# A change to a kernel

A Trainium2 kernel in raw Bass. Each change is traced through the code before it is run; then its result is given, and at the end why.

## The inputs

From the reference program:

~~~python
kernel_name = 'mk_flamingo_gated_d4_seqx_r8_30cc56'
~~~

The reference program's inputs, by name, type and shape:

~~~text
x: float32 [16, 64, 128]
ctx_1024: float32 [16, 64, 128]
fside_Bx16xSxS2_0: float32 [16, 16, 64, 64]
fside_SxS2_0: float32 [64, 64]
mask_BxS2_bf0: bool [16, 64]
mask_BxS_bf1: bool [16, 64]
g_xattn: float32 [4]
g_ffn: float32 [4]
L0_xattn_Wq: float32 [128, 128]
L0_xattn_bq: float32 [128]
L0_xattn_Wk: float32 [128, 128]
L0_xattn_bk: float32 [128]
L0_xattn_Wv: float32 [128, 128]
L0_xattn_bv: float32 [128]
L0_xattn_Wo: float32 [128, 128]
L0_xattn_bo: float32 [128]
L0_ffn_shared_up: float32 [512, 128]
L0_ffn_shared_gate: float32 [512, 128]
L0_ffn_shared_down: float32 [128, 512]
L0_ffn_routed_up: float32 [7, 512, 128]
L0_ffn_routed_gate: float32 [7, 512, 128]
L0_ffn_routed_down: float32 [7, 128, 512]
L0_ffn_router_w: float32 [7, 128]
L1_xattn_Wq: float32 [128, 128]
L1_xattn_bq: float32 [128]
L1_xattn_Wk: float32 [128, 128]
L1_xattn_bk: float32 [128]
L1_xattn_Wv: float32 [128, 128]
L1_xattn_bv: float32 [128]
L1_xattn_Wo: float32 [128, 128]
L1_xattn_bo: float32 [128]
L1_ffn_gate_w: float32 [16, 128]
L1_ffn_expert_bias: float32 [16]
L1_ffn_w1: float32 [16, 64, 128]
L1_ffn_b1: float32 [16, 64]
L1_ffn_w2: float32 [16, 128, 64]
L1_ffn_b2: float32 [16, 128]
L1_ffn_w3: float32 [16, 64, 128]
L1_ffn_b3: float32 [16, 64]
L1_ffn_sw1: float32 [128, 128]
L1_ffn_sb1: float32 [128]
L1_ffn_sw2: float32 [128, 128]
L1_ffn_sb2: float32 [128]
L1_ffn_sw3: float32 [128, 128]
L1_ffn_sb3: float32 [128]
L2_xattn_W_q: float32 [128, 128]
L2_xattn_b_q: float32 [128]
L2_xattn_W_k: float32 [128, 128]
L2_xattn_b_k: float32 [128]
L2_xattn_W_v: float32 [128, 128]
L2_xattn_b_v: float32 [128]
L2_xattn_W_o: float32 [128, 128]
L2_xattn_b_o: float32 [128]
L2_ffn_gate_w: float32 [16, 128]
L2_ffn_gate_b: float32 [16]
L2_ffn_We1: float32 [16, 128, 64]
L2_ffn_be1: float32 [16, 64]
L2_ffn_We2: float32 [16, 64, 128]
L2_ffn_be2: float32 [16, 128]
L2_ffn_We3: float32 [16, 128, 64]
L2_ffn_be3: float32 [16, 64]
L2_ffn_ws1: float32 [128, 128]
L2_ffn_bs1: float32 [128]
L2_ffn_ws2: float32 [128, 128]
L2_ffn_bs2: float32 [128]
L2_ffn_ws3: float32 [128, 128]
L2_ffn_bs3: float32 [128]
L3_xattn_W_q: float32 [128, 128]
L3_xattn_W_k: float32 [128, 128]
L3_xattn_W_v: float32 [128, 128]
L3_xattn_W_o: float32 [128, 128]
L3_ffn_W_router: float32 [8, 128]
L3_ffn_b_router: float32 [8]
L3_ffn_experts_inter: float32 [8, 128, 512]
L3_ffn_experts_out: float32 [8, 512, 128]
~~~

## The kernel

This version passes the check below. Parts that the changes do not touch are left out, as marked.

~~~python
from contextlib import ExitStack
import concourse.bass as bass
from concourse import mybir
ALU = mybir.AluOpType
ACT = mybir.ActivationFunctionType
AX_X = mybir.AxisListType.X
F32 = mybir.dt.float32
F16 = mybir.dt.float16
U8 = mybir.dt.uint8
P = 128
B, S, D = 16, 64, 128
HEADS, HD = 16, 8
LAYERS = 4
TILES = B * S // P
HALF = 512
HP = HEADS // 2
SCALE = HD ** -0.5
EPS = 1e-5
NEG = -1e30
CAPACITY = 160
EXPERTS = [7, 16, 16, 8]
ROUTER_AT = [0, 7, 23, 39]
CHUNKS = [32, 9, 9, 32]
PER_EXPERT = [4, 9, 9, 4]
MATS = [3, 3, 3, 2]
UNITS = [2 * c for c in CHUNKS]
UNIT_AT = [sum(UNITS[:l]) for l in range(LAYERS + 1)]
FFN_COLS = [CHUNKS[l] * MATS[l] * P for l in range(LAYERS)]
GRAIN = 768
AW_COLS = 18 * P
AW_FIRST = 6 * P
COMB = 17
SUMS = [16, 2, 2, 16]
LAST_FIRST = [59, 16, 16, 59]
COUNT_AT = 12
ROUTER_FIRST = 6
SUM_AT = [sum(SUMS[:l]) for l in range(LAYERS + 1)]
GRAINS = []
for _l in range(LAYERS):
    for _c in range(0, FFN_COLS[_l], GRAIN):
        GRAINS.append((_l, _c, min(GRAIN, FFN_COLS[_l] - _c)))
GRAIN_AT = [next(n for n, g in enumerate(GRAINS) if g[0] == l) for l in range(LAYERS)]
GRAIN_LATE = GRAIN_AT[3] + 5
def unit(l, u):
    if l in (0, 3):
        k = PER_EXPERT[l]
        e, t, place = u // (2 * k), u // k % 2, u % k
        return k * e + place, t, e, place
    return u // 2, u % 2, 0, u // 2
def mat(l, m):
    return m if l == 0 else 2 + 4 * l + m
def bc_last(ap, n):
    return ap.unsqueeze(len(ap.shape)).broadcast_to(list(ap.shape) + [n])
def bc_mid(ap, n):
    return ap.unsqueeze(1).broadcast_to([ap.shape[0], n, ap.shape[1]])
def build(nc, a):
    ctx = ExitStack()
    with ctx:
        def sb(name, shape, dt=F32):
            return ctx.enter_context(nc.sbuf_tensor(name, shape, dt))
        def sem(name):
            return ctx.enter_context(nc.semaphore(name))
        bank = [ctx.enter_context(nc.psum_tensor(f"bank{i}", [P, 512], F32)) for i in range(8)]
        X = sb("X", [P, TILES, D])
        XN = sb("XN", [P, TILES // 2, D])
        xT = sb("xT", [P, 2, B * S], F16)
        QZ = sb("QZ", [P, 2, 2, B * S], F16)
        KT = sb("KT", [P, 2, B * S], F16)
        KM = sb("KM", [P, 2, HD, B * S], F16)
        VH = sb("VH", [P, B, HP, 2, HD + 1], F16)
        VL = sb("VL", [P, B, HP, 2, HD + 1], F16)
        CT = sb("CT", [P, 2, B, 2, S], F16)
        AW = sb("AW", [P, 2, 18, P], F16)
        WA = sb("WA", [P, 2, FFN_COLS[0]], F16)
        WB = sb("WB", [P, 2, FFN_COLS[1]], F16)
        stage = sb("stage", [P, 2, GRAIN])
        CB = sb("CB", [P, 4, B * S])
        work = sb("work", [P, 4096])
        ident = sb("ident", [P, P])
        before = sb("before", [P, P], F16)
        ones16 = sb("ones16", [P, P], F16)
        ones8 = sb("ones8", [P, TILES])
        expo = sb("expo", [P, TILES])
        cols = sb("cols", [P, 50])
        rope = sb("rope", [P, 2, S])
        BO = sb("BO", [P, LAYERS, D])
        TG = sb("TG", [P, 8])
        RW = sb("RW", [P, 2, 47], F16)
        rw32 = sb("rw32", [P, 47])
        RB = sb("RB", [P, 40])
        SXS = sb("SXS", [P, S])
# ... lines 92 to 94 left out
        QM = sb("QM", [P, TILES])
        B2 = sb("B2", [COMB, 2, D])
        REV = sb("REV", [P, HEADS])
        bn = sb("bn", [P, TILES, 6])
        mv = sb("mv", [P, TILES, 2])
        veps = sb("veps", [P, TILES])
        rstd = sb("rstd", [P, TILES])
        top = sb("top", [P, 2, HEADS])
        rden = sb("rden", [P, 2, HEADS])
        ON = [sb(f"ON{i}", [P, D]) for i in range(2)]
        OT = sb("OT", [P, 2, P], F16)
# ... lines 106 to 110 left out
        BIAS = CB[:, 0:2, :].rearrange("p i (h k) -> p i h k", h=HEADS)
        prob = [work[:, 0:1024], work[:, 1024:2048]]
        PT = [[work[:, at:at + 512].bitcast(F16) for at in (lo, lo + 512)] for lo in (2048, 3072)]
# ... lines 114 to 116 left out
        hl = work[:, 3072:4096].bitcast(F16).rearrange("p (s n) -> p s n", s=4)
        raw = WB[:, :, :].rearrange("p a n -> p (a n)").bitcast(F32)
        comb_dram = nc.dram_tensor("comb_scratch", [2, COMB, B * S], F32, kind="Internal").ap()
        names = """first_in consts_in rw_in aw0_in aw_in ctx_in x_in fside_in0 fside_in1 stage_in0 stage_in1 km_in km_zero
        comb_out comb_in0 comb_in1 comb_in2 comb_in3 out_done
        ident_made consts_made tanh_made q_zero aw_hi aw_lo ctx_hi ctx_lo rw_hi rw_lo
        dve_step pool_step split_hi split_lo bias_ready
        var_ready rstd_ready xn_ready xn_turned xh_ready xl_ready
        k_proj k_rot k_hi k_lo v_proj v_hi v_lo q_proj q_rot q_hi q_lo
        scores shifted probs pt_turned pt_hi pt_lo pv o_norm o_turned ot_hi ot_lo y_done x_attn
        logits copied exp_in exp_out counts_in counts comb_ready comb_turned combT_ready
        gate_done up_done silu_done h32_done hh_done hl_done down_done sum_done sum_read x_out""".split()
        s = {n: sem(n) for n in names}
        def aw(i, hl):
            return AW[:, hl, i, :]
        def weight(l, chunk, m, hl):
            at = (chunk * MATS[l] + m) * P
            return (WA if l in (0, 3) else WB)[:, hl, at:at + P]
        def grain_of(l, chunk):
            return GRAIN_AT[l] + ((chunk + 1) * MATS[l] * P - 1) // GRAIN + 1
        def turn_bank(n, t):
            return bank[(4 if n == 2 else 6) + t]
        block = ctx.enter_context(nc.Block())
        @block.sync
        def _(sp):
# ... lines 142 to 144 left out
            for dst, src in ((cols[:, :], a["cols"]), (rope[:, :, :], a["rope"]),
                             (TG[:, :], a["gates"].partition_broadcast(P))):
                sp.dma_start(dst, src).then_inc(s["first_in"], 16)
            sp.dma_start(raw[:, AW_FIRST:AW_COLS], a["attn_w"][:, AW_FIRST:AW_COLS]).then_inc(s["aw_in"], 16)
            sp.dma_start(rw32[:, :], a["router_w"]).then_inc(s["rw_in"], 16)
# ... lines 150 to 155 left out
            ):
                sp.dma_start(dst, src).then_inc(s["consts_in"], 16)
            def load_grain(n):
                l, c, w = GRAINS[n]
                if n >= 2:
                    sp.wait_ge(s["split_lo"], n - 1)
                sp.dma_start(stage[:, n % 2, 0:w], a[f"ffn_w{l}"][:, c:c + w]).then_inc(s[f"stage_in{n % 2}"], 16)
            def place_keys(l):
                sp.wait_ge(s["k_lo"], 2 * l + 2)
                if l == 0:
                    sp.wait_ge(s["km_zero"], 2)
                else:
                    sp.wait_ge(s["scores"], TILES * l)
                for j in range(HD):
                    for r in (0, S):
                        lo = r + HD * j
                        sp.dma_start(KM[lo:lo + HD, :, j, :], KT[lo:lo + HD, :, :]).then_inc(s["km_in"], 16)
            def load_fside(p):
                if p >= 2:
                    sp.wait_ge(s["shifted"], TILES + p - 1)
                sp.dma_start(BIAS[:, p % 2, :, :].rearrange("p h k -> p (h k)"),
                             a["fside"][p]).then_inc(s[f"fside_in{p % 2}"], 16)
            def spread_comb(l):
                sp.wait_ge(s["combT_ready"], l)
                sp.dma_start(comb_dram[l - 1], combT[:, :]).then_inc(s["comb_out"], 16)
                sp.wait_ge(s["comb_out"], 16 * l)
                for j in range(8):
                    if j >= 4:
                        sp.wait_ge(s["h32_done"], UNIT_AT[l] + 2 * (j - 4 + 1) + 2)
                    for e in range(2):
                        sp.dma_start(CB[S * e:S * e + S, j % 4, :],
                                     comb_dram[l - 1, 1 + 2 * j + e].partition_broadcast(S)
                                     ).then_inc(s[f"comb_in{j % 4}"], 16)
            for n in range(2):
                load_grain(n)
            place_keys(0)
            for n in range(2, GRAIN_AT[2]):
                load_grain(n)
            load_fside(0)
            load_fside(1)
            place_keys(1)
            for n in range(GRAIN_AT[2], GRAIN_AT[2] + 2):
                load_grain(n)
            for p in range(2, TILES):
                load_fside(p)
            place_keys(2)
            spread_comb(1)
            for n in range(GRAIN_AT[2] + 2, GRAIN_LATE + 2):
                load_grain(n)
            place_keys(3)
            spread_comb(2)
            for n in range(GRAIN_LATE + 2, len(GRAINS)):
                load_grain(n)
            for t in range(2):
                sp.wait_ge(s["sum_read"], SUM_AT[4] - 1 + t)
                sp.dma_start(a["out"].rearrange("(t p) d -> p t d", p=P)[:, 4 * t:4 * t + 4, :],
                             X[:, 4 * t:4 * t + 4, :]).then_inc(s["out_done"], 16)
            sp.wait_ge(s["out_done"], 32)
        @block.gpsimd
        def _(pool):
            steps = [0]
            def step(ins):
                steps[0] += 1
                ins.then_inc(s["pool_step"], 1)
            def settle():
                pool.wait_ge(s["pool_step"], steps[0])
            def link(ins):
                step(ins)
                settle()
            link(pool.memset(ident[:, :], 0.0))
            link(pool.memset(before[:, :], 1.0))
            link(pool.memset(expo[:, :], -0.5))
            pool.affine_select(out=ident[:, :], in_=ident[:, :], compare_op=ALU.not_equal, fill=1.0, base=0,
                               pattern=[[-1, P]], channel_multiplier=1).then_inc(s["ident_made"], 1)
            pool.wait_ge(s["ident_made"], 1)
            pool.memset(QZ[:, :, :, :].rearrange("p r h n -> p (r h n)").bitcast(F32), 0.0).then_inc(s["q_zero"], 1)
            pool.wait_ge(s["q_zero"], 1)
            for hl_ in range(2):
                pool.memset(KM[:, hl_, :, :].rearrange("p j n -> p (j n)").bitcast(F32), 0.0
                            ).then_inc(s["km_zero"], 1)
                pool.wait_ge(s["km_zero"], hl_ + 1)
            for v in (VH, VL):
                link(pool.memset(v[:, :, :, :, :].rearrange("p b h e d -> p (b h e d)"), 0.0))
            for e in range(2):
                link(pool.memset(VH[S * e:S * e + S, :, :, e, HD], 1.0))
            link(pool.affine_select(out=before[:, :], in_=before[:, :], compare_op=ALU.is_gt, fill=0.0, base=0,
                                    pattern=[[1, P]], channel_multiplier=-1))
            link(pool.memset(ones16[:, :], 1.0))
            link(pool.memset(ones8[:, :], 1.0))
            for j in range(HEADS):
                link(pool.memset(REV[:, j:j + 1], float(HEADS - j)))
            pool.memset(REV[:, 0:1], float(HEADS)).then_inc(s["consts_made"], 1)
            pool.wait_ge(s["consts_made"], 1)
            def split_grain(n):
                l, c, w = GRAINS[n]
                dst = WA if l in (0, 3) else WB
                pool.wait_ge(s[f"stage_in{n % 2}"], 16 * (n // 2 + 1))
                if n == GRAIN_AT[1]:
                    pool.wait_ge(s["aw_lo"], 2)
                    pool.wait_ge(s["ctx_lo"], 2)
                if n == GRAIN_AT[2]:
                    pool.wait_ge(s["down_done"], UNIT_AT[2])
                if n == GRAIN_AT[3]:
                    pool.wait_ge(s["down_done"], UNIT_AT[1])
                pool.tensor_copy(dst[:, 0, c:c + w], stage[:, n % 2, 0:w]).then_inc(s["split_hi"], 1)
                pool.wait_ge(s["split_hi"], n + 1)
                pool.tensor_tensor(dst[:, 1, c:c + w], stage[:, n % 2, 0:w], dst[:, 0, c:c + w],
                                   ALU.subtract).then_inc(s["split_lo"], 1)
                pool.wait_ge(s["split_lo"], n + 1)
            def low_halves(l):
                at = UNIT_AT[l]
                for u in range(UNITS[l]):
                    pool.wait_ge(s["hh_done"], at + u + 1)
                    if u >= 4:
                        pool.wait_ge(s["down_done"], at + u - 3)
                    pool.tensor_tensor(hl[:, u % 4, :], h32[u % 2], hh[:, u % 4, :], ALU.subtract
                                       ).then_inc(s["hl_done"], 1)
                    pool.wait_ge(s["hl_done"], at + u + 1)
            def powers(n):
                for t in range(2):
                    pool.wait_ge(s["var_ready"], 2 * n + t + 1)
                    pool.tensor_tensor(rstd[:, 4 * t:4 * t + 4], veps[:, 4 * t:4 * t + 4],
                                       expo[:, 4 * t:4 * t + 4], ALU.pow).then_inc(s["rstd_ready"], 1)
                    pool.wait_ge(s["rstd_ready"], 2 * n + t + 1)
            def add_bias(p):
                pool.wait_ge(s[f"fside_in{p % 2}"], 16 * (p // 2 + 1))
                if p == 0:
                    pool.wait_ge(s["copied"], 1)
                pool.tensor_tensor(BIAS[:, p % 2, :, :], BIAS[:, p % 2, :, :], bc_mid(base[:, p, :], HEADS),
                                   ALU.add).then_inc(s["bias_ready"], 1)
                pool.wait_ge(s["bias_ready"], p + 1)
            powers(0)
            for n in range(GRAIN_AT[0], GRAIN_AT[2]):
                split_grain(n)
            powers(1)
            for p in range(2):
                add_bias(p)
            powers(2)
            for p in range(2, TILES):
                add_bias(p)
            powers(3)
            low_halves(1)
            powers(4)
            for n in range(GRAIN_AT[2], GRAIN_LATE):
                split_grain(n)
            powers(5)
            low_halves(2)
            powers(6)
            for n in range(GRAIN_LATE, len(GRAINS)):
                split_grain(n)
            powers(7)
        @block.scalar
        def _(act):
            def split_weights(lo, hi, arrived):
                act.wait_ge(s[arrived], 16)
                act.activation(AW[:, 0, lo:hi, :].rearrange("p i n -> p (i n)"), raw[:, P * lo:P * hi], ACT.Copy
                               ).then_inc(s["aw_hi"], 1)
            def keys(l):
                for t in range(2):
                    dst = KT[:, 0, HALF * t:HALF * t + HALF]
                    if t == 0 and l:
                        act.wait_ge(s["km_in"], 256 * l)
                    if l == 0:
                        act.wait_ge(s["k_rot"], t + 1)
                        act.activation(dst, work[:, HALF * t:HALF * t + HALF], ACT.Copy).then_inc(s["k_hi"], 1)
                    else:
                        act.wait_ge(s["k_proj"], 2 * l + t + 1)
                        act.activation(dst, bank[t][:, :], ACT.Identity, bias=cols[:, 3 * l + 1:3 * l + 2]
                                       ).then_inc(s["k_hi"], 1)
            def values(l):
                if l == 0:
                    act.wait_ge(s["consts_made"], 1)
                else:
                    act.wait_ge(s["pv"], TILES * l)
                for j in range(4):
                    act.wait_ge(s["v_proj"], 4 * l + j + 1)
                    for e in range(2):
# ... lines 333 to 335 left out
                        ins = act.activation(dst, src, ACT.Copy)
                    ins.then_inc(s["v_hi"], 1)
            def turned(n, t):
                act.wait_ge(s["xn_turned"], 2 * n + t + 1)
                act.activation(xT[:, 0, HALF * t:HALF * t + HALF], turn_bank(n, t)[:, :], ACT.Copy
                               ).then_inc(s["xh_ready"], 1)
            def queries(l, t):
# ... lines 343 to 345 left out
                else:
                    act.wait_ge(s["q_proj"], 2 * l + t + 1)
                    if t == 0:
                        act.wait_ge(s["scores"], TILES * l)
                for r in range(2):
                    rows = slice(S * r, S * r + S)
                    dst = QZ[rows, r, 0, HALF * t:HALF * t + HALF]
                    if l == 0:
                        ins = act.activation(dst, work[rows, HALF * t:HALF * t + HALF], ACT.Copy)
                    else:
                        ins = act.activation(dst, bank[t][rows, :], ACT.Identity, bias=cols[rows, 3 * l:3 * l + 1])
                ins.then_inc(s["q_hi"], 1)
            def attention(l):
                exp_scale = 2.0 if l == 1 else SCALE
                for k in range(TILES + 4):
                    if 1 <= k <= TILES:
                        i = TILES * l + k - 1
                        for g in range(2):
                            act.wait_ge(s["pt_turned"], 2 * i + g + 1)
                            if i >= 2:
                                act.wait_ge(s["pv"], i - 1)
                            act.activation(PT[i % 2][0][:, HALF * g:HALF * g + HALF], bank[4 + g][:, :], ACT.Copy
                                           ).then_inc(s["pt_hi"], 1)
                    if k < TILES:
                        i = TILES * l + k
                        act.wait_ge(s["shifted"], i + 1)
                        act.activation(prob[k % 2], prob[k % 2], ACT.Exp, scale=exp_scale).then_inc(s["probs"], 1)
                    if 3 <= k < TILES + 3:
                        i = TILES * l + k - 3
                        act.wait_ge(s["o_turned"], i + 1)
                        act.wait_ge(s["y_done"], i)
                        act.activation(OT[:, 0, :], bank[7][:, 0:P], ACT.Identity, bias=cols[:, 3 * l + 2:3 * l + 3]
                                       ).then_inc(s["ot_hi"], 1)
                    if l < 3 and k == TILES + 1:
                        keys(l + 1)
                    if l < 3 and k == TILES + 2:
                        values(l + 1)
            def ffn(l):
                at = UNIT_AT[l]
                def exponent():
                    act.wait_ge(s["exp_in"], l + 1)
                    act.activation(rt[1][:, 0:TILES * EXPERTS[l]], rt[1][:, 0:TILES * EXPERTS[l]], ACT.Exp,
                                   scale=-1.0 if l == 1 else 1.0).then_inc(s["exp_out"], 1)
                for u in range(UNITS[l] + 1):
                    if l == 3 and u < UNITS[l]:
                        act.wait_ge(s["gate_done"], at + u + 1)
                        if u >= 4:
                            act.wait_ge(s["down_done"], at + u - 3)
                        act.activation(hh[:, u % 4, :], bank[u % 4][:, :], ACT.Relu).then_inc(s["hh_done"], 1)
                    if l < 3 and u < UNITS[l]:
# ... lines 396 to 401 left out
                    if l < 3 and u >= 1:
                        v = u - 1
                        act.wait_ge(s["h32_done"], at + v + 1)
                        if v >= 4:
                            act.wait_ge(s["down_done"], at + v - 3)
                        act.activation(hh[:, v % 4, :], h32[v % 2], ACT.Copy).then_inc(s["hh_done"], 1)
                    if u == 0:
                        turned(2 * l + 1, 1)
# ... lines 410 to 414 left out
            for e in range(2):
                act.activation(CT[:, 0, :, e, :], ctx32, ACT.Copy).then_inc(s["ctx_hi"], 1)
            turned(0, 0)
            turned(0, 1)
# ... lines 419 to 425 left out
            act.wait_ge(s["rw_in"], 16)
            act.activation(RW[:, 0, :], rw32[:, :], ACT.Copy).then_inc(s["rw_hi"], 1)
            for l in range(LAYERS):
                if l:
# ... lines 430 to 437 left out
        def _(pe):
            def three(out, lhsT, rhs, start=True, stop=True):
                pe.matmul(out, lhsT(0), rhs(0), start=start, stop=False, skip_group_check=True)
                pe.matmul(out, lhsT(1), rhs(0), start=False, stop=False, skip_group_check=True)
                return pe.matmul(out, lhsT(0), rhs(1), start=False, stop=stop, skip_group_check=True)
            def project(out, w, src, t):
                return three(out, lambda h: aw(w, h), lambda h: src(h)[:, HALF * t:HALF * t + HALF] if src else
                             CT[:, h, 8 * t:8 * t + 8, 0, :])
            def keys(l):
                if l == 0:
                    pe.wait_ge(s["aw_lo"], 1)
                    pe.wait_ge(s["ctx_lo"], 2)
                    pe.wait_ge(s["xl_ready"], 2)
                else:
                    pe.wait_ge(s["shifted"], TILES * l)
                    pe.wait_ge(s["aw_lo"], 2)
                for t in range(2):
                    mm = project(bank[t][:, :].rearrange("p (b k) -> p b k", b=8), mat(l, 1), None, t)
                    if l == 0:
                        mm = project(bank[6 + t][:, :].rearrange("p (b k) -> p b k", b=8), mat(0, 5), None, t)
                    mm.then_inc(s["k_proj"], 1)
            def values(l, chunks):
                for j in chunks:
                    for b in range(4):
                        mm = three(bank[2 + j][:, P * b:P * b + P],
                                   lambda h: CT[:, h, 4 * j + b, :, :].rearrange("p e k -> p (e k)"),
                                   lambda h: aw(mat(l, 2), h), start=(b == 0))
                    mm.then_inc(s["v_proj"], 1)
            def turn_normed(n, t):
                if n == 0 and t == 0:
                    pe.wait_ge(s["ident_made"], 1)
                pe.wait_ge(s["xn_ready"], 2 * n + t + 1)
                for q in range(4):
                    mm = pe.transpose(turn_bank(n, t)[:, P * q:P * q + P], XN[:, q, :], ident[:, :])
                mm.then_inc(s["xn_turned"], 1)
            def xn_split(n, t):
                pe.wait_ge(s["xh_ready"], 2 * n + t + 1)
                pe.wait_ge(s["xl_ready"], 2 * n + t + 1)
            def queries(l, t):
                xn_split(2 * l, t)
                if l == 0:
                    pe.wait_ge(s["k_rot"], t + 1)
                    pe.wait_ge(s["v_lo"], t + 1)
                mm = project(bank[t][:, :], mat(l, 0), lambda h: xT[:, h, :], t)
                if l == 0:
                    mm = project(bank[2 + t][:, :], mat(0, 4), lambda h: xT[:, h, :], t)
                mm.then_inc(s["q_proj"], 1)
            def take_scores(l, p):
                i = TILES * l + p
                if p == 0:
                    pe.wait_ge(s["km_in"], 256 * (l + 1))
                    pe.wait_ge(s["q_lo"], 2 * l + 2)
                    pe.wait_ge(s["q_hi"], 2 * l + 2)
                if p >= 2:
                    pe.wait_ge(s["shifted"], i - 1)
                for ha, hb in ((0, 0), (1, 0), (0, 1)):
                    for r in range(2):
                        for b in range(2):
                            tok = slice(P * p + S * b, P * p + S * b + S)
                            mm = pe.matmul(bank[2 * (p % 2) + r][S * b:S * b + S, :].rearrange("p (j k) -> p j k", j=HD),
                                           QZ[:, r, ha, tok], KM[:, hb, :, tok],
                                           start=(ha == 0 and hb == 0), stop=(hb == 1))
                mm.then_inc(s["scores"], 1)
            def turn_probs(l, p):
                i = TILES * l + p
                pe.wait_ge(s["probs"], i + 1)
                for g in range(2):
                    if i >= 1:
                        pe.wait_ge(s["pt_lo"], 2 * i - 1 + g)
                    for q in range(4):
                        at = (4 * g + q) * P
                        mm = pe.transpose(bank[4 + g][:, P * q:P * q + P], prob[p % 2][:, at:at + P], ident[:, :])
                    mm.then_inc(s["pt_turned"], 1)
            def weigh_values(l, p):
                i = TILES * l + p
# ... lines 513 to 515 left out
                if i >= 1:
                    pe.wait_ge(s["o_norm"], i)
                for g in range(2):
                    pe.wait_ge(s["pt_hi"], 2 * i + g + 1)
                    pe.wait_ge(s["pt_lo"], 2 * i + g + 1)
                    for q in range(4 * g, 4 * g + 4):
                        for ha, v in ((0, VH), (1, VH), (0, VL)):
                            for b in range(2):
                                mm = pe.matmul(bank[6][S * b:S * b + S, 18 * q:18 * q + 18],
# ... lines 525 to 527 left out
                                               skip_group_check=True)
                mm.then_inc(s["pv"], 1)
            def turn_out(l, p):
                i = TILES * l + p
                pe.wait_ge(s["o_norm"], i + 1)
                if i >= 1:
                    pe.wait_ge(s["x_attn"], i)
                pe.transpose(bank[7][:, 0:P], ON[p % 2][:, :], ident[:, :]).then_inc(s["o_turned"], 1)
            def project_out(l, p):
                i = TILES * l + p
                pe.wait_ge(s["ot_hi"], i + 1)
                pe.wait_ge(s["ot_lo"], i + 1)
                three(bank[7][:, P:2 * P], lambda h: OT[:, h, :], lambda h: aw(mat(l, 3), h)
                      ).then_inc(s["y_done"], 1)
            def attention(l):
                take_scores(l, 0)
                for k in range(TILES + 4):
                    if k >= 4:
                        project_out(l, k - 4)
                    if 1 <= k <= TILES:
                        turn_probs(l, k - 1)
                    if k + 1 < TILES:
                        take_scores(l, k + 1)
                    if 2 <= k < TILES + 2:
                        weigh_values(l, k - 2)
                    if 3 <= k < TILES + 3:
                        turn_out(l, k - 3)
                    if l < 3 and k == TILES:
                        keys(l + 1)
                        values(l + 1, (0, 1))
                    if l < 3 and k == TILES + 1:
                        pe.wait_ge(s["pt_lo"], 2 * TILES * (l + 1))
                        values(l + 1, (2, 3))
                    if k == TILES + 2:
                        pe.wait_ge(s["o_norm"], TILES * (l + 1))
                        turn_normed(2 * l + 1, 0)
            def ffn(l):
                at, experts = UNIT_AT[l], EXPERTS[l]
                def second_half():
                    pe.wait_ge(s["x_attn"], TILES * (l + 1))
                    turn_normed(2 * l + 1, 1)
                def logits():
                    xn_split(2 * l + 1, 1)
                    if l == 0:
                        pe.wait_ge(s["rw_lo"], 1)
                    for q in range(TILES):
                        mm = three(bank[7][:, experts * q:experts * q + experts],
                                   lambda h: xT[:, h, P * q:P * q + P],
                                   lambda h: RW[:, h, ROUTER_AT[l]:ROUTER_AT[l] + experts], start=(q == 0))
                    mm.then_inc(s["logits"], 1)
# ... lines 578 to 619 left out
                def turn_comb():
                    pe.wait_ge(s["comb_ready"], l + 1)
                    for q in range(TILES):
                        mm = pe.transpose(bank[6 + q // 4][0:COMB, P * (q % 4):P * (q % 4) + P],
                                          comb[:, COMB * q:COMB * q + COMB], ident[:, :])
                    mm.then_inc(s["comb_turned"], 1)
                def count():
                    pe.wait_ge(s["counts_in"], 1)
                    pe.wait_ge(s["consts_made"], 1)
                    pe.matmul(bank[7][:, 0:64], before[:, :], mask16[:, :], start=True, stop=False,
                              skip_group_check=True)
                    for q in range(TILES - 1):
                        mm = pe.matmul(bank[7][:, 8 * q + 8:64].rearrange("p (t e) -> p t e", e=8), ones16[:, :],
                                       bc_mid(mask16[:, 8 * q:8 * q + 8], TILES - 1 - q),
                                       start=False, stop=(q == TILES - 2), skip_group_check=True)
                    mm.then_inc(s["counts"], 1)
# ... lines 636 to 668 left out
        def _(dve):
            steps = [0]
            def step(ins):
                steps[0] += 1
                ins.then_inc(s["dve_step"], 1)
            def settle():
                dve.wait_ge(s["dve_step"], steps[0])
            def link(ins):
                step(ins)
                settle()
            tt, ts, stt = dve.tensor_tensor, dve.tensor_scalar, dve.scalar_tensor_tensor
            def split_weights(lo, hi, n):
                dve.wait_ge(s["aw_hi"], n)
                tt(AW[:, 1, lo:hi, :].rearrange("p i n -> p (i n)"), raw[:, P * lo:P * hi],
                   AW[:, 0, lo:hi, :].rearrange("p i n -> p (i n)"), ALU.subtract).then_inc(s["aw_lo"], 1)
            def split_context():
                dve.wait_ge(s["ctx_hi"], 2)
                ctx32 = raw[:, AW_COLS:AW_COLS + B * S].rearrange("p (b k) -> p b k", b=B)
                for e in range(2):
                    tt(CT[:, 1, :, e, :], ctx32, CT[:, 0, :, e, :], ALU.subtract).then_inc(s["ctx_lo"], 1)
            def prepare():
                dve.wait_ge(s["rw_hi"], 1)
                tt(RW[:, 1, :], rw32[:, :], RW[:, 0, :], ALU.subtract).then_inc(s["rw_lo"], 1)
                dve.wait_ge(s["consts_in"], 16 * 7)
                step(dve.tensor_copy(QM[:, :], qm8[:, :]))
                link(ts(base[:, :, :], pad8[:, :, :], NEG, None, ALU.mult))
                stt(base[:, :, :], bc_mid(SXS[:, :], TILES), 0.5, base[:, :, :], ALU.mult, ALU.add
                    ).then_inc(s["copied"], 1)
            def rotate(l, sem_in, count, even, swap, b0, b1, done, t):
                dve.wait_ge(s[sem_in], count)
                ra = work[:, HALF * t:HALF * t + HALF].rearrange("p (b k) -> p b k", b=8)
                rb = work[:, 1024 + HALF * t:1024 + HALF * t + HALF].rearrange("p (b k) -> p b k", b=8)
                step(stt(ra, even[:, :].rearrange("p (b k) -> p b k", b=8), cols[:, b0:b0 + 1],
                         bc_mid(rope[:, 0, :], 8), ALU.add, ALU.mult))
                link(stt(rb, swap[:, :].rearrange("p (b k) -> p b k", b=8), cols[:, b1:b1 + 1],
                         bc_mid(rope[:, 1, :], 8), ALU.add, ALU.mult))
                tt(ra, ra, rb, ALU.add).then_inc(s[done], 1)
            def keys(l):
                if l == 0:
                    dve.wait_ge(s["first_in"], 48)
                    for t in range(2):
                        rotate(l, "k_proj", t + 1, bank[t], bank[6 + t], 1, 49, "k_rot", t)
                for t in range(2):
                    dve.wait_ge(s["k_hi"], 2 * l + t + 1)
                    half = slice(HALF * t, HALF * t + HALF)
                    if l == 0:
                        tt(KT[:, 1, half], work[:, half], KT[:, 0, half], ALU.subtract).then_inc(s["k_lo"], 1)
                    else:
                        stt(KT[:, 1, half], bank[t][:, :], cols[:, 3 * l + 1:3 * l + 2], KT[:, 0, half],
                            ALU.add, ALU.subtract).then_inc(s["k_lo"], 1)
            def values(l, chunks):
                for j in chunks:
                    dve.wait_ge(s["v_hi"], 4 * l + j + 1)
                    for e in range(2):
                        rows = slice(S * e, S * e + S)
                        src = bank[2 + j][rows, :].rearrange("p (b h e d) -> p (b h) e d", b=4, h=HP, e=2)[:, :, e, :]
                        hi, lo = (v[rows, 4 * j:4 * j + 4, :, e, 0:HD].rearrange("p b h d -> p (b h) d")
                                  for v in (VH, VL))
                        ins = tt(lo, src, hi, ALU.subtract)
                    ins.then_inc(s["v_lo"], 1)
            def stats(q):
                link(dve.bn_stats(bn[:, q, :], X[:, q, :]))
                step(dve.bn_aggr(mv[:, q, :], bn[:, q, :]))
            def variance(n, t, with_stats):
                if with_stats:
                    if n:
                        dve.wait_ge(s["sum_read"], SUM_AT[n // 2] - 1 + t)
                    for q in range(4 * t, 4 * t + 4):
                        stats(q)
                settle()
                if n:
                    dve.wait_ge(s["rstd_ready"], 2 * (n - 1) + t + 1)
                ts(veps[:, 4 * t:4 * t + 4], mv[:, 4 * t:4 * t + 4, 1], EPS, None, ALU.add
                   ).then_inc(s["var_ready"], 1)
            def normalise_tokens(n, t):
                dve.wait_ge(s["rstd_ready"], 2 * n + t + 1)
                if n or t:
                    dve.wait_ge(s["xn_turned"], 2 * n + t)
                for q in range(4):
                    tile = 4 * t + q
                    ins = ts(XN[:, q, :], X[:, tile, :], mv[:, tile, 0:1], rstd[:, tile:tile + 1],
                             ALU.subtract, ALU.mult)
                ins.then_inc(s["xn_ready"], 1)
            def turned(n, t):
                dve.wait_ge(s["xh_ready"], 2 * n + t + 1)
                half = slice(HALF * t, HALF * t + HALF)
                tt(xT[:, 1, half], turn_bank(n, t)[:, :], xT[:, 0, half], ALU.subtract).then_inc(s["xl_ready"], 1)
            def queries(l, t):
                dve.wait_ge(s["q_hi"], 2 * l + t + 1)
                for r in range(2):
                    rows = slice(S * r, S * r + S)
                    half = slice(HALF * t, HALF * t + HALF)
                    if l == 0:
                        ins = tt(QZ[rows, r, 1, half], work[rows, half], QZ[rows, r, 0, half], ALU.subtract)
                    else:
                        ins = stt(QZ[rows, r, 1, half], bank[t][rows, :], cols[rows, 3 * l:3 * l + 1],
                                  QZ[rows, r, 0, half], ALU.add, ALU.subtract)
                ins.then_inc(s["q_lo"], 1)
            def attention(l):
                def shift(p):
                    i = TILES * l + p
                    dve.wait_ge(s["scores"], i + 1)
                    if i >= 2:
                        dve.wait_ge(s["pt_turned"], 2 * i - 2)
                    three_d = prob[p % 2].rearrange("p (h k) -> p h k", h=HEADS)
                    pairs = [(bank[2 * (p % 2) + r][:, :].rearrange("p (h k) -> p h k", h=HD),
                              three_d[:, HD * r:HD * r + HD, :], slice(HD * r, HD * r + HD)) for r in range(2)]
                    if l == 1:
                        dve.wait_ge(s["bias_ready"], p + 1)
                    for ps, dst, heads in pairs:
                        if l == 3:
                            ins = ts(dst, ps, 50.0 / SCALE, -50.0 / SCALE, ALU.min, ALU.max)
                        elif l == 1:
                            step(stt(dst, ps, SCALE / 2, BIAS[:, p % 2, heads, :], ALU.mult, ALU.add))
                        else:
                            step(dve.tensor_reduce(top[:, p % 2, heads], ps, AX_X, ALU.max))
                    if l == 1:
                        settle()
                        link(dve.tensor_reduce(top[:, p % 2, :], three_d, AX_X, ALU.max))
                        ins = tt(three_d, three_d, bc_last(top[:, p % 2, :], S), ALU.subtract)
                    elif l != 3:
                        settle()
                        for ps, dst, heads in pairs:
                            ins = tt(dst, ps, bc_last(top[:, p % 2, heads], S), ALU.subtract)
                    ins.then_inc(s["shifted"], 1)
                def normalise(p):
                    i = TILES * l + p
                    dve.wait_ge(s["pv"], i + 1)
                    o = bank[6][:, 0:HEADS * (HD + 1)].rearrange("p (h d) -> p h d", h=HEADS)
                    link(dve.reciprocal(rden[:, p % 2, :], o[:, :, HD]))
                    if l == 3:
                        link(ts(rden[:, p % 2, :], rden[:, p % 2, :], QM[:, p:p + 1], None, ALU.mult))
                    if i >= 2:
                        dve.wait_ge(s["o_turned"], i - 1)
                    tt(ON[p % 2][:, :].rearrange("p (h d) -> p h d", h=HEADS), o[:, :, 0:HD],
                       bc_last(rden[:, p % 2, :], HD), ALU.mult).then_inc(s["o_norm"], 1)
                def add_out(p):
                    i = TILES * l + p
                    dve.wait_ge(s["y_done"], i + 1)
                    stt(X[:, p, :], bank[7][:, P:2 * P], TG[:, l:l + 1], X[:, p, :], ALU.mult, ALU.add
                        ).then_inc(s["x_attn"], 1)
                    dve.wait_ge(s["x_attn"], i + 1)
                    stats(p)
                for k in range(TILES + 4):
# ... lines 813 to 816 left out
                    if 1 <= k <= TILES:
                        i = TILES * l + k - 1
                        for g in range(2):
                            dve.wait_ge(s["pt_hi"], 2 * i + g + 1)
                            half = slice(HALF * g, HALF * g + HALF)
                            tt(PT[i % 2][1][:, half], bank[4 + g][:, :], PT[i % 2][0][:, half], ALU.subtract
                               ).then_inc(s["pt_lo"], 1)
                    if 2 <= k < TILES + 2:
                        normalise(k - 2)
                    if 3 <= k < TILES + 3:
                        i = TILES * l + k - 3
                        dve.wait_ge(s["ot_hi"], i + 1)
                        stt(OT[:, 1, :], bank[7][:, 0:P], cols[:, 3 * l + 2:3 * l + 3], OT[:, 0, :],
                            ALU.add, ALU.subtract).then_inc(s["ot_lo"], 1)
                    if k == 0 and l < 3:
                        if l == 0:
# ... lines 833 to 848 left out
            def router(l, part):
# ... lines 850 to 852 left out
                T = [r[:, 0:n] for r in rt]
                def first_max(src, sel, small, small2, tmp, groups, width):
                    sm, sm2 = small[:, 0:groups], small2[:, 0:groups]
                    link(dve.tensor_reduce(sm, v3(src, groups), AX_X, ALU.max))
                    link(tt(v3(sel, groups), v3(src, groups), bc_last(sm, width), ALU.is_equal))
                    link(tt(v3(tmp, groups), v3(sel, groups), bc_mid(REV[:, HEADS - width:HEADS], groups), ALU.mult))
                    link(dve.tensor_reduce(sm2, v3(tmp, groups), AX_X, ALU.max))
                    link(tt(v3(sel, groups), v3(tmp, groups), bc_last(sm2, width), ALU.is_equal))
                def largest(src, groups, width):
                    w = groups * width
                    first_max(src, T[3][:, 0:w], rs[0], rs[1], T[4][:, 0:w], groups, width)
                    link(stt(T[5][:, 0:w], T[3][:, 0:w], NEG, src, ALU.mult, ALU.add))
                def second(groups, width):
                    w = groups * width
                    first_max(T[5][:, 0:w], T[6][:, 0:w], rs[2], rs[1], T[4][:, 0:w], groups, width)
                    link(tt(T[3][:, 0:w], T[3][:, 0:w], T[6][:, 0:w], ALU.add))
# ... lines 869 to 871 left out
                if part == 0:
# ... lines 873 to 881 left out
                    else:
                        link(dve.tensor_reduce(rs[5][:, 0:TILES], v3(T[0]), AX_X, ALU.max))
                        tt(v3(T[1]), v3(T[0]), bc_last(rs[5][:, 0:TILES], e), ALU.subtract).then_inc(s["exp_in"], 1)
                if part == 1 and l != 1:
                    dve.wait_ge(s["exp_out"], l + 1)
# ... lines 887 to 929 left out
            def spread(l):
                dve.wait_ge(s["comb_turned"], l)
                step(dve.tensor_copy(combT[:, 0:HALF], bank[6][0:COMB, :]))
                dve.tensor_copy(combT[:, HALF:2 * HALF], bank[7][0:COMB, :]).then_inc(s["combT_ready"], 1)
# ... lines 934 to 954 left out
                def rest(u):
                    dve.wait_ge(s["hh_done"], at + u + 1)
                    if u >= 4:
                        dve.wait_ge(s["down_done"], at + u - 3)
                    if l == 3:
                        stt(hl[:, u % 4, :], bank[u % 4][:, :], 0.0, hh[:, u % 4, :], ALU.max, ALU.subtract
                            ).then_inc(s["hl_done"], 1)
                    else:
                        tt(hl[:, u % 4, :], h32[u % 2], hh[:, u % 4, :], ALU.subtract).then_inc(s["hl_done"], 1)
# ... lines 964 to 1039 left out
def kernel(**inputs):
# ... lines 1041 to 1063 left out
    rope = np.stack([np.tile(np.cos(angle), (HEADS, 1)), np.tile(np.sin(angle) * sign, (HEADS, 1))], 1)
    def slices(*ms):
        return np.stack(ms, 2).reshape(P, -1)
    def wide(m):
        return m.reshape(P, -1, P)
    def tall(m):
        return m.reshape(-1, P, P).transpose(1, 0, 2)
    def hidden(first, rest, flip):
        parts = ([first] if first is not None else []) + list(rest)
        return [p.T for p in parts] if flip else parts
# ... lines 1074 to 1107 left out
    aps = {k: nc.dram_tensor(f"in_{k}", x.shape, mybir.dt.from_np(x.dtype), kind="ExternalInput").ap()
           for k, x in arrays.items()}
    aps["out"] = nc.dram_tensor("out_x", (B * S, D), F32, kind="ExternalOutput").ap()
# ... lines 1111 to 1114 left out
~~~

## The check

Each version is built for the chip and then run in the instruction-level simulator with its race detector on. The run must end, and the outputs must be finite and agree with the reference within bounds. A version can fail by a data race, a semaphore race, a deadlock, NaN or inf, wrong values, a read of memory that it has not written, or a refusal by the build. The simulator fills memory that was never written with NaN and refuses most reads of bytes that still belong to an earlier tile.

## Change 1, to the kernel above

~~~diff
--- before.py
+++ after.py
@@ -40,7 +40,11 @@
     for _c in range(0, FFN_COLS[_l], GRAIN):
         GRAINS.append((_l, _c, min(GRAIN, FFN_COLS[_l] - _c)))
 GRAIN_AT = [next(n for n, g in enumerate(GRAINS) if g[0] == l) for l in range(LAYERS)]
-GRAIN_LATE = GRAIN_AT[3] + 5
+SPLIT_AT = [[range(2 * p, 2 * p + 2) for p in range(TILES)],
+            [range(GRAIN_AT[1] + p, min(GRAIN_AT[1] + p + 1, GRAIN_AT[2])) for p in range(TILES)],
+            [range(GRAIN_AT[2] + 2 * p, min(GRAIN_AT[2] + 2 * p + 2, len(GRAINS))) for p in range(TILES)],
+            [range(0)] * TILES]
+assert [n for layer in SPLIT_AT for r in layer for n in r] == list(range(len(GRAINS)))
 def unit(l, u):
     if l in (0, 3):
         k = PER_EXPERT[l]
@@ -123,7 +127,7 @@
         dve_step pool_step split_hi split_lo bias_ready
         var_ready rstd_ready xn_ready xn_turned xh_ready xl_ready
         k_proj k_rot k_hi k_lo v_proj v_hi v_lo q_proj q_rot q_hi q_lo
-        scores shifted probs pt_turned pt_hi pt_lo pv o_norm o_turned ot_hi ot_lo y_done x_attn
+        scores maxima shifted shifted_last probs pt_turned pt_hi pt_lo pv o_norm o_turned ot_hi ot_lo y_done x_attn
         logits copied exp_in exp_out counts_in counts comb_ready comb_turned combT_ready
         gate_done up_done silu_done h32_done hh_done hl_done down_done sum_done sum_read x_out""".split()
         s = {n: sem(n) for n in names}
@@ -189,23 +193,23 @@
             for n in range(2):
                 load_grain(n)
             place_keys(0)
-            for n in range(2, GRAIN_AT[2]):
+            for n in range(2, GRAIN_AT[1]):
                 load_grain(n)
             load_fside(0)
             load_fside(1)
             place_keys(1)
-            for n in range(GRAIN_AT[2], GRAIN_AT[2] + 2):
+            for n in range(GRAIN_AT[1], GRAIN_AT[1] + 2):
                 load_grain(n)
             for p in range(2, TILES):
                 load_fside(p)
+                if GRAIN_AT[1] + p < GRAIN_AT[2] + 2:
+                    load_grain(GRAIN_AT[1] + p)
             place_keys(2)
             spread_comb(1)
-            for n in range(GRAIN_AT[2] + 2, GRAIN_LATE + 2):
+            for n in range(GRAIN_AT[2] + 2, len(GRAINS)):
                 load_grain(n)
             place_keys(3)
             spread_comb(2)
-            for n in range(GRAIN_LATE + 2, len(GRAINS)):
-                load_grain(n)
             for t in range(2):
                 sp.wait_ge(s["sum_read"], SUM_AT[4] - 1 + t)
                 sp.dma_start(a["out"].rearrange("(t p) d -> p t d", p=P)[:, 4 * t:4 * t + 4, :],
@@ -228,6 +232,13 @@
             pool.affine_select(out=ident[:, :], in_=ident[:, :], compare_op=ALU.not_equal, fill=1.0, base=0,
                                pattern=[[-1, P]], channel_multiplier=1).then_inc(s["ident_made"], 1)
             pool.wait_ge(s["ident_made"], 1)
+            def powers(n):
+                for t in range(2):
+                    pool.wait_ge(s["var_ready"], 2 * n + t + 1)
+                    pool.tensor_tensor(rstd[:, 4 * t:4 * t + 4], veps[:, 4 * t:4 * t + 4],
+                                       expo[:, 4 * t:4 * t + 4], ALU.pow).then_inc(s["rstd_ready"], 1)
+                    pool.wait_ge(s["rstd_ready"], 2 * n + t + 1)
+            powers(0)
             pool.memset(QZ[:, :, :, :].rearrange("p r h n -> p (r h n)").bitcast(F32), 0.0).then_inc(s["q_zero"], 1)
             pool.wait_ge(s["q_zero"], 1)
             for hl_ in range(2):
@@ -246,18 +257,9 @@
                 link(pool.memset(REV[:, j:j + 1], float(HEADS - j)))
             pool.memset(REV[:, 0:1], float(HEADS)).then_inc(s["consts_made"], 1)
             pool.wait_ge(s["consts_made"], 1)
-            def split_grain(n):
+            def low_grain(n):
                 l, c, w = GRAINS[n]
                 dst = WA if l in (0, 3) else WB
-                pool.wait_ge(s[f"stage_in{n % 2}"], 16 * (n // 2 + 1))
-                if n == GRAIN_AT[1]:
-                    pool.wait_ge(s["aw_lo"], 2)
-                    pool.wait_ge(s["ctx_lo"], 2)
-                if n == GRAIN_AT[2]:
-                    pool.wait_ge(s["down_done"], UNIT_AT[2])
-                if n == GRAIN_AT[3]:
-                    pool.wait_ge(s["down_done"], UNIT_AT[1])
-                pool.tensor_copy(dst[:, 0, c:c + w], stage[:, n % 2, 0:w]).then_inc(s["split_hi"], 1)
                 pool.wait_ge(s["split_hi"], n + 1)
                 pool.tensor_tensor(dst[:, 1, c:c + w], stage[:, n % 2, 0:w], dst[:, 0, c:c + w],
                                    ALU.subtract).then_inc(s["split_lo"], 1)
@@ -271,39 +273,36 @@
                     pool.tensor_tensor(hl[:, u % 4, :], h32[u % 2], hh[:, u % 4, :], ALU.subtract
                                        ).then_inc(s["hl_done"], 1)
                     pool.wait_ge(s["hl_done"], at + u + 1)
-            def powers(n):
-                for t in range(2):
-                    pool.wait_ge(s["var_ready"], 2 * n + t + 1)
-                    pool.tensor_tensor(rstd[:, 4 * t:4 * t + 4], veps[:, 4 * t:4 * t + 4],
-                                       expo[:, 4 * t:4 * t + 4], ALU.pow).then_inc(s["rstd_ready"], 1)
-                    pool.wait_ge(s["rstd_ready"], 2 * n + t + 1)
+            def shift(p):
+                pool.wait_ge(s["maxima"], p + 1)
+                dst = prob[p % 2][:, HALF:2 * HALF].rearrange("p (h k) -> p h k", h=HD)
+                pool.tensor_tensor(dst, dst, bc_last(top[:, p % 2, HD:2 * HD], S), ALU.subtract
+                                   ).then_inc(s["shifted_last"], 1)
+                pool.wait_ge(s["shifted_last"], p + 1)
             def add_bias(p):
                 pool.wait_ge(s[f"fside_in{p % 2}"], 16 * (p // 2 + 1))
                 if p == 0:
                     pool.wait_ge(s["copied"], 1)
+                if p >= 2:
+                    pool.wait_ge(s["shifted"], TILES + p - 1)
                 pool.tensor_tensor(BIAS[:, p % 2, :, :], BIAS[:, p % 2, :, :], bc_mid(base[:, p, :], HEADS),
                                    ALU.add).then_inc(s["bias_ready"], 1)
                 pool.wait_ge(s["bias_ready"], p + 1)
-            powers(0)
-            for n in range(GRAIN_AT[0], GRAIN_AT[2]):
-                split_grain(n)
-            powers(1)
-            for p in range(2):
-                add_bias(p)
-            powers(2)
-            for p in range(2, TILES):
-                add_bias(p)
-            powers(3)
-            low_halves(1)
-            powers(4)
-            for n in range(GRAIN_AT[2], GRAIN_LATE):
-                split_grain(n)
-            powers(5)
-            low_halves(2)
-            powers(6)
-            for n in range(GRAIN_LATE, len(GRAINS)):
-                split_grain(n)
-            powers(7)
+            for l in range(LAYERS):
+                if l:
+                    powers(2 * l)
+                for p in range(TILES):
+                    if l == 1 and p == 0:
+                        add_bias(0)
+                    if l == 1:
+                        shift(p)
+                    if l == 1 and p + 1 < TILES:
+                        add_bias(p + 1)
+                    for n in SPLIT_AT[l][p]:
+                        low_grain(n)
+                powers(2 * l + 1)
+                if l in (1, 2):
+                    low_halves(l)
         @block.scalar
         def _(act):
             def split_weights(lo, hi, arrived):
@@ -355,6 +354,18 @@
                     else:
                         ins = act.activation(dst, bank[t][rows, :], ACT.Identity, bias=cols[rows, 3 * l:3 * l + 1])
                 ins.then_inc(s["q_hi"], 1)
+            def high_grain(n):
+                l, c, w = GRAINS[n]
+                act.wait_ge(s[f"stage_in{n % 2}"], 16 * (n // 2 + 1))
+                if n == GRAIN_AT[1]:
+                    act.wait_ge(s["aw_lo"], 2)
+                    act.wait_ge(s["ctx_lo"], 2)
+                if n == GRAIN_AT[2]:
+                    act.wait_ge(s["down_done"], UNIT_AT[2])
+                if n == GRAIN_AT[3]:
+                    act.wait_ge(s["down_done"], UNIT_AT[1])
+                act.activation((WA if l in (0, 3) else WB)[:, 0, c:c + w], stage[:, n % 2, 0:w], ACT.Copy
+                               ).then_inc(s["split_hi"], 1)
             def attention(l):
                 exp_scale = 2.0 if l == 1 else SCALE
                 for k in range(TILES + 4):
@@ -369,6 +380,8 @@
                     if k < TILES:
                         i = TILES * l + k
                         act.wait_ge(s["shifted"], i + 1)
+                        if l == 1:
+                            act.wait_ge(s["shifted_last"], k + 1)
                         act.activation(prob[k % 2], prob[k % 2], ACT.Exp, scale=exp_scale).then_inc(s["probs"], 1)
                     if 3 <= k < TILES + 3:
                         i = TILES * l + k - 3
@@ -376,6 +389,9 @@
                         act.wait_ge(s["y_done"], i)
                         act.activation(OT[:, 0, :], bank[7][:, 0:P], ACT.Identity, bias=cols[:, 3 * l + 2:3 * l + 3]
                                        ).then_inc(s["ot_hi"], 1)
+                    if k < TILES:
+                        for n in SPLIT_AT[l][k]:
+                            high_grain(n)
                     if l < 3 and k == TILES + 1:
                         keys(l + 1)
                     if l < 3 and k == TILES + 2:
@@ -784,8 +800,10 @@
                             step(dve.tensor_reduce(top[:, p % 2, heads], ps, AX_X, ALU.max))
                     if l == 1:
                         settle()
-                        link(dve.tensor_reduce(top[:, p % 2, :], three_d, AX_X, ALU.max))
-                        ins = tt(three_d, three_d, bc_last(top[:, p % 2, :], S), ALU.subtract)
+                        dve.tensor_reduce(top[:, p % 2, :], three_d, AX_X, ALU.max).then_inc(s["maxima"], 1)
+                        dve.wait_ge(s["maxima"], p + 1)
+                        ins = tt(three_d[:, 0:HD, :], three_d[:, 0:HD, :], bc_last(top[:, p % 2, 0:HD], S),
+                                 ALU.subtract)
                     elif l != 3:
                         settle()
                         for ps, dst, heads in pairs:
~~~

### Trace

1. Hunks in order.
 - Constants: `GRAIN_LATE` goes, `SPLIT_AT` and an assert come.
 - Semaphores: `maxima` and `shifted_last` are new.
 - SP: order of `load_grain` and `load_fside`.
 - Pool: `powers(0)` moves before the QZ, KM, VH and VL memsets; `split_grain` becomes `low_grain`; `shift(p)` is new on `prob` and `top`; `add_bias` gains a wait; the main sequence becomes a loop.
 - ACT: `high_grain`, an extra wait before Exp, and grains at each k.
 - DVE: for l == 1 the subtraction covers heads 0..7 only, with `maxima` on the reduce.

2. Constants. `FFN_COLS` is 12288, 3456, 3456, 8192, so the grains number 16, 5, 5, 11; `GRAIN_AT` = [0, 16, 21, 26], 37 in all. `SPLIT_AT[0]` gives 0..15 and `SPLIT_AT[1]` gives 16..20, then empty ranges (p = 6 is range(22, 21)). `SPLIT_AT[2]` gives 21+2p and 22+2p, ending 35, 36. The concatenation is 0..36, so the assert holds. `UNIT_AT` = [0, 64, 82, 100, 164].

3. Does moving `powers(0)` up lose an input or close a cycle? `expo` is filled through `link` and `ident_made` is awaited, both earlier. It waits for `var_ready` 1 and 2, from DVE `variance(0, t)`, whose statistics come from X. The printed users of the delayed memsets come later, among them SP `place_keys(0)`, which waits `km_zero` 2 after `k_lo`, and ACT `values(0)`, which waits `consts_made`. PE `keys(0)` already needs `xl_ready` 2, which follows `rstd_ready`. The top-level DVE prologue and parts of ACT's are left out; no printed line makes the variance depend on a memset.

4. Are the removed waits kept? `split_grain` held `stage_in`, `aw_lo` 2 and `ctx_lo` 2 at grain 16, `down_done` 82 at 21, and `down_done` 64 at 26. All five stand in `high_grain` on ACT. Pool's low write follows `pool.wait_ge(s["split_hi"], n + 1)`, and ACT increments that only after its own waits. So the overwrite of `raw` inside WB, and of old weights, is ordered for both halves. `stage` slot n%2 is reloaded only at `split_lo` ≥ n-1, after both readers of grain n-2. At n = 21 the wait is 16*11 on slot 1, and grains 1, 3, ..., 21 are eleven loads.

5. Can layer 0 stall? SP loads grains 0 and 1, places keys, then load 2 waits `split_lo` 1. ACT at k = 0 does Exp, then high 0 and 1; Pool does low 0 and 1; load 2 and 3 follow; ACT at k = 1 does high 2 and 3. At k = 7 grains 14 and 15 need `split_lo` 13 and 14, whose grains 12 and 13 belong to k = 6. Pool reaches `powers(1)` only after low 15. DVE's normalising must wait for that, but tile 3's `x_attn` comes no earlier than PE's `project_out` at k = 7, and ACT's k = 7 waits (`pt_turned` of tile 6, `shifted` of tile 7, `o_turned` of tile 4) rest on DVE work from about k = 6 plus that `add_out`. No edge leads from high 15 back to `rstd_ready`. Part of DVE's attention loop is left out, so its exact place is not known.

6. Layer 1, SP against Pool. SP: load 16 (`split_lo` 15), load 17 (16), fside 2 (`shifted` 9), load 18 (17), fside 3 (10), load 19 (18), and so on to fside 6, load 22 (21), fside 7 (14).
 Pool p = 0: bias 0, shift 0, bias 1, low 16. p = 1: shift 1, bias 2, low 17. p = 2: shift 2, bias 3, low 18.
 Bias 3 needs fside 3, behind load 18, which needs low 16: done at p = 0. Bias 5 needs fside 5, behind load 20 and low 18: done at p = 2. Bias 7 at p = 6 needs load 22 and low 20: done at p = 4. Each dependence points backwards.

7. Can Pool's low grains starve DVE's `bias_ready`? Bias p sits behind low 16+p-2, which needs ACT's high grain at k = p-2. That follows ACT's waits on `shifted` of tile p-2 and `o_turned` of tile p-5, all work before DVE's shift of tile p. It also needs load 16+p-2, behind fside p-2 with `shifted` of tile p-4. The chain descends in p.

8. The split shift. DVE's two `stt` writes into `prob` go through `step`, then `settle()`, then the reduce with `maxima`, then `dve.wait_ge(s["maxima"], p + 1)`. That wait is needed: the Trainium skill's VectorE page states that the drain does not make a same-engine read-after-write safe. Pool waits `maxima` p+1, hence sees all of `prob` and `top`. Its destination is columns 512..1023 as [P, 8, 64], with `top[:, p % 2, 8:16]` broadcast to the same shape; DVE takes columns 0..511. They are disjoint and cover 16 heads. Operands are fp32 in SBUF, legal for GpSimd.

9. Could Exp or a later shift touch bytes Pool still uses? ACT waits `shifted` and `act.wait_ge(s["shifted_last"], k + 1)` before the in-place Exp. DVE's reuse of `prob[p % 2]` and `top[:, p % 2]` two tiles on waits `pt_turned` 2i-2, the finished transpose of tile i-2; PE waited `probs`, and ACT waited `shifted_last`. Layer 2's i = 16 waits 30, covering tile 14, and i = 17 waits 32, covering tile 15. The reuse is closed by that chain.

10. Does `shifted` now come too early for its other readers? PE's `take_scores` and `keys` use it to free banks 0..3. Those banks are read only by the `stt` steps settled before, so releasing them is sound. SP's `load_fside` uses it to free BIAS, also read by those `stt`s. `add_bias` waits `shifted` 8+p-1, met before the DMA it also waits for.

11. Layer 2. Grains 21 and 22 are already staged. ACT k = 0 waits `down_done` 82, the finished layer 1, which the loop order supplies. Load 23 sits behind `spread_comb(1)`, whose largest `h32_done` is 64+2*4+2 = 74 of 82, and then needs `split_lo` 22. Load 36 needs `split_lo` 35, grain 34 of k = 6. `place_keys(3)` after load 36 needs `k_lo` 8, produced only after ACT's k = 9, so no inversion. Layer 3 weights enter WA while layer 2 runs on WB; `down_done` 64 proves layer 0 finished with WA.

12. Pool order elsewhere: `powers` 0..7 ascend, and `low_halves(1)` and `(2)` follow `powers(3)` and `(5)` as before. Values are unchanged: an ACT Copy to fp16 and an exact residual, as other weights are split already. The PE lines waiting on grains in ffn are left out; `split_lo` still counts grains with the same meaning. Semaphores stay under the 256 on the core, of which some are reserved.

13. Weighing. No fault is found. The riskiest access is Pool's in-place subtraction on the second half of `prob` beside DVE and ACT; it is closed by `maxima` before and `shifted_last` ahead of Exp. The remaining doubt is a stall through left-out DVE or ACT lines around `powers(0)` or `powers(1)`. The forecast is a pass.

Verdict before the run: it passes the check (chance of passing: 87 in 100).

### Result

The version passed the check.

## Why change 1 passed

A near version was refused by the build:

~~~text
ValueError: I-349 (InstTensorTensor): ins[0], tensor 'bank1', is in PSUM, which the Pool engine (nc.gpsimd) cannot read or write, and the compiler refuses it. Issue this instruction on nc.vector or nc.scalar, or give it a tensor in SBUF
  line 1140, in kernel: build(nc, aps)
  line 218, in build: @block.gpsimd
  line 302, in _: shift(l, p)
  line 283, in shift: pool.tensor_tensor(dst, src, bc_last(top[:, p % 2, HD:2 * HD], S), ALU.subtract
~~~

From that version to this one (the hunks that bear on the fault; 3 others are left out):

~~~diff
--- before.py
+++ after.py
@@ -274,14 +274,10 @@
                                        ).then_inc(s["hl_done"], 1)
                     pool.wait_ge(s["hl_done"], at + u + 1)
-            def shift(l, p):
-                i = TILES * l + p
-                pool.wait_ge(s["maxima"], i + 1)
-                if i >= 2:
-                    pool.wait_ge(s["pt_turned"], 2 * i - 2)
+            def shift(p):
+                pool.wait_ge(s["maxima"], p + 1)
                 dst = prob[p % 2][:, HALF:2 * HALF].rearrange("p (h k) -> p h k", h=HD)
-                src = dst if l == 1 else bank[2 * (p % 2) + 1][:, :].rearrange("p (h k) -> p h k", h=HD)
-                pool.tensor_tensor(dst, src, bc_last(top[:, p % 2, HD:2 * HD], S), ALU.subtract
+                pool.tensor_tensor(dst, dst, bc_last(top[:, p % 2, HD:2 * HD], S), ALU.subtract
                                    ).then_inc(s["shifted_last"], 1)
-                pool.wait_ge(s["shifted_last"], i + 1)
+                pool.wait_ge(s["shifted_last"], p + 1)
             def add_bias(p):
                 pool.wait_ge(s[f"fside_in{p % 2}"], 16 * (p // 2 + 1))
@@ -299,6 +295,6 @@
                     if l == 1 and p == 0:
                         add_bias(0)
-                    if l < 3:
-                        shift(l, p)
+                    if l == 1:
+                        shift(p)
                     if l == 1 and p + 1 < TILES:
                         add_bias(p + 1)
@@ -804,20 +798,15 @@
                             step(stt(dst, ps, SCALE / 2, BIAS[:, p % 2, heads, :], ALU.mult, ALU.add))
                         else:
-                            ins = dve.tensor_reduce(top[:, p % 2, heads], ps, AX_X, ALU.max)
-                            if heads.start:
-                                ins.then_inc(s["maxima"], 1)
-                            else:
-                                step(ins)
+                            step(dve.tensor_reduce(top[:, p % 2, heads], ps, AX_X, ALU.max))
                     if l == 1:
                         settle()
                         dve.tensor_reduce(top[:, p % 2, :], three_d, AX_X, ALU.max).then_inc(s["maxima"], 1)
-                        dve.wait_ge(s["maxima"], i + 1)
+                        dve.wait_ge(s["maxima"], p + 1)
                         ins = tt(three_d[:, 0:HD, :], three_d[:, 0:HD, :], bc_last(top[:, p % 2, 0:HD], S),
                                  ALU.subtract)
                     elif l != 3:
-                        dve.wait_ge(s["maxima"], i + 1)
                         settle()
-                        ps, dst, heads = pairs[0]
-                        ins = tt(dst, ps, bc_last(top[:, p % 2, heads], S), ALU.subtract)
+                        for ps, dst, heads in pairs:
+                            ins = tt(dst, ps, bc_last(top[:, p % 2, heads], S), ALU.subtract)
                     ins.then_inc(s["shifted"], 1)
                 def normalise(p):
~~~

The change could most easily have broken where Pool takes half of the shift. At layer 1 Pool gets only SBUF operands: DVE's `stt` steps have already moved the scores from the banks into `prob`, so `pool.tensor_tensor(dst, dst, bc_last(top[:, p % 2, HD:2 * HD], S), ALU.subtract` works in place. Layers 0 and 2 never reach it, because `if l == 1:` guards `shift(p)` and DVE keeps the loop over both entries of `pairs` there.

The near version called `shift(l, p)` under `if l < 3` and chose `src = dst if l == 1 else bank[2 * (p % 2) + 1]`. Its first call, l = 0 and p = 0, gives `bank[1]`, the `bank1` that the message names in `shift`. The rule is stated by the message and by the Trainium skill's PSUM page alike: GpSimd cannot read or write PSUM.

Order holds in the code too. `maxima` p+1 follows the settled `stt` writes and the reduce, so Pool sees finished `prob` and `top`. DVE takes heads 0 to 7 and Pool heads 8 to 15, which are disjoint. ACT waits for both `shifted` and `shifted_last` before the in-place Exp. DVE's reuse two tiles later waits `pt_turned` 2i-2, which lies behind that Exp. The near run ended at the build, so it tests none of this ordering.

The trace in hindsight. Steps 8 and 9 decided it: step 8 noted that the operands are "fp32 in SBUF, legal for GpSimd", the point on which the near version failed, and step 9 closed the reuse. One phrase is false. Step 12 has an "exact residual", but `WA` and `WB` are F16, so the fp32 difference is rounded when stored. The counts recomputed agree: 37 grains, `UNIT_AT` [0, 64, 82, 100, 164], load 22 after `split_lo` 21, `h32_done` 74. Step 5 rested on a guess about left-out DVE attention lines ("from about k = 6"), and step 3 on the left-out prologues. The pass settles the stall doubt around `powers(0)` and `powers(1)` in the simulator; a chip run is not run.

To carry over. When part of a Vector step moves to GpSimd, check for every layer branch that each operand is already in SBUF, and that the consumer waits for both halves before it overwrites them in place.
